# A change to a kernel

A Trainium2 kernel in raw Bass. Each change is traced through the code before it is run; then its result is given, and at the end why.

## The inputs

From the reference program:

~~~python
kernel_name = 'mk_decoder_postln_d1_seqx_r2_4d4750'
~~~

The reference program's inputs, by name, type and shape:

~~~text
x: float32 [16, 256, 512]
ctx_1024: float32 [16, 256, 512]
mask_BxSxS2_ik1: int32 [16, 256, 256]
L0_attn_Wq: float32 [1024, 512]
L0_attn_bq: float32 [1024]
L0_attn_Wk: float32 [1024, 512]
L0_attn_bk: float32 [1024]
L0_attn_Wv: float32 [1024, 512]
L0_attn_bv: float32 [1024]
L0_attn_Wo: float32 [512, 1024]
L0_attn_bo: float32 [512]
L0_xattn_Wv: float32 [512, 64]
L0_xattn_Wk: float32 [512, 64]
L0_xattn_Wq: float32 [512, 64]
L0_xattn_Wo: float32 [64, 512]
L0_xattn_bo: float32 [512]
L0_ffn_gate_weight: float32 [32, 512]
L0_ffn_gate_up_proj: float32 [32, 768, 512]
L0_ffn_down_proj: float32 [32, 512, 384]
~~~

## The kernel

This version passes the check below. Parts that the changes do not touch are left out, as marked.

~~~python
import concourse.bass as bass
from concourse import mybir
from contextlib import ExitStack
F32 = mybir.dt.float32
F16 = mybir.dt.float16
I32 = mybir.dt.int32
ALU = mybir.AluOpType
ACT = mybir.ActivationFunctionType
AX = mybir.AxisListType
P = 128
B, S, D = 16, 256, 512
N = B * S
# ... lines 13 to 15 left out
EC = E // P
TT = S // P
NX, TOP, CAP, F = 32, 8, 512, 384
FC = F // P
CC = CAP // P
# ... lines 21 to 29 left out
def count(b, per, c=0):
    return b * per + c
def past(eng, sem, value):
    if isinstance(value, int) and value <= 0:
        return
    eng.wait_ge(sem, value)
def wait_apart(eng, sem, value, held, times):
    if not isinstance(value, int):
        value = eng.snap(eng.to_reg(value))
    eng.wait_ge(held, times)
    past(eng, sem, value)
def build(nc, xT, x_rows, ctxT, mask, wqT, wkT, wvT, woT, bq, bk, bv, bo,
          x_wv, x_wk, x_wq, x_wo, x_bo, gateT, wguT, wdnT, out):
    ctx = ExitStack()
    with ctx:
# ... lines 45 to 62 left out
        before = sb("before", [P, P], F16)
# ... lines 64 to 94 left out
        stats1 = sb("stats1", [P, TT, 6])
        mv1 = sb("mv1", [P, TT, 2])
        ve1 = sb("ve1", [P, TT])
# ... lines 98 to 108 left out
        k2 = sb("k2", [XD, 2, S], F16)
# ... lines 110 to 176 left out
        HX = NX // 2
        s_const = sem("s_const")
# ... lines 179 to 189 left out
        v_mm, v_hi, v_lo = sem("v_mm"), sem("v_hi"), sem("v_lo")
        pv_mm, o_hi, o_lo = sem("pv_mm"), sem("o_hi"), sem("o_lo")
        wo_mm, xb_done = sem("wo_mm"), sem("xb_done")
        ln1, ln1_rstd, x1_done, x1b_done = sem("ln1"), sem("ln1_rstd"), sem("x1_done"), sem("x1b_done")
        x1t_mm, x1t_hi, x1t_lo = sem("x1t_mm"), sem("x1t_hi"), sem("x1t_lo")
        ct_hi, ct_lo = sem("ct_hi"), sem("ct_lo")
        kv_mm, kv_hi, kv_lo = sem("kv_mm"), sem("kv_hi"), sem("kv_lo")
# ... lines 197 to 202 left out
        ln2, ln2_rstd, x2_done = sem("ln2"), sem("ln2_rstd"), sem("x2_done")
        st_x2 = sem("st_x2")
        x2t_mm, x2t_done = sem("x2t_mm"), sem("x2t_done")
        gate_mm, rt_exp, rt = sem("gate_mm"), sem("rt_exp"), sem("rt")
        pos_mm, oh_done, slot_mm, slot_done = sem("pos_mm"), sem("oh_done"), sem("slot_mm"), sem("slot_done")
# ... lines 208 to 216 left out
        st_zero = sem("st_zero")
        ld_acc = [sem("ld_acc0"), sem("ld_acc1")]
        ln3, ln3_rstd, out_done = sem("ln3"), sem("ln3_rstd"), sem("out_done")
        st_out = [sem("st_out0"), sem("st_out1")]
        RT = 27
# ... lines 222 to 234 stand in the diff
            return ap[bass.ds(b * S, S), :].rearrange("(t p) n -> p t n", p=P)
        block = ctx.enter_context(nc.Block())
        @block.sync
        def _(sp):
            def weight(n, dst, src):
# ... lines 240 to 258 left out
                sp.dma_start(stage[:, 0, k * DC * XD:(k + 1) * DC * XD].rearrange("p (c n) -> p c n", c=DC),
                             src.rearrange("(c p) n -> p c n", p=P)).then_inc(ld_w[0], 16)
            weight(5, stage[0:XD, 1, 0:D], x_wo)
            def load_expert(e, k):
                sp.dma_start(stage[:, k, 0:WGU].rearrange("p (c f) -> p c f", c=DC),
# ... lines 264 to 270 stand in the diff
                    sp.dma_start(xt32[:, :, :], xT[:, cols(r)].rearrange("(c p) n -> p c n", p=P)).then_inc(ld_x, 16)
                if tail:
                    t = r - 1
                    if isinstance(r, int) and r == 1:
                        sp.wait_ge(w_split_hi, SETUP)
# ... lines 276 to 281 left out
                    past(sp, ln1, count(t, 7))
# ... lines 283 to 288 left out
                if isinstance(r, int) and r == 1:
                    load_expert(0, 0)
            rounds(sp, work)
            sp.wait_ge(slot_mm, B * 2)
# ... lines 293 to 299 left out
            with sp.Fori(0, NX - 3, 2) as e:
# ... lines 301 to 315 left out
            with sp.Fori(0, N // GR - 3, 2) as g:
# ... lines 317 to 325 left out
        def _(pe):
# ... lines 327 to 332 left out
            def qk_pair(b, j):
                if j == 0:
                    pe.wait_ge(xt_lo, count(b, 1, 1))
                if isinstance(b, int) and b == 0 and j == 0:
# ... lines 337 to 343 left out
            def scores(b, j):
# ... lines 345 to 347 left out
                for n, (a, c) in enumerate(PARTS):
                    for t in range(TT):
                        for h in range(2):
                            hp = slice(h * DK, (h + 1) * DK)
                            mm = pe.matmul(ps_s[h][:, t * S:(t + 1) * S],
                                           qk[hp, j % 2, a, t * P:(t + 1) * P], qk[hp, j % 2, c, S:2 * S],
# ... lines 354 to 368 stand in the diff
            def turn(b, j):
                pe.wait_ge(p_done, count(b, EC, j + 1))
                past(pe, pt_lo, count(b, 2 * EC, 2 * j))
                for h in range(2):
                    for c in range(2):
                        for t in range(TT):
                            mm = pe.transpose(ps_t[h][:, c * S + t * P:c * S + (t + 1) * P],
                                              probs[:, j % 2, h, t, c * P:(c + 1) * P], ident[:, :])
# ... lines 377 to 384 stand in the diff
                        for h in range(2):
                            mm = pe.matmul(ps_o[h * DK:(h + 1) * DK, 0:S],
                                           v[:, a, i, (2 * j + h) * DK:(2 * j + h + 1) * DK],
                                           pT[:, j % 2, c, h, i * S:(i + 1) * S],
                                           start=(n == 0 and i == 0), stop=(n == 2 and i == 1),
                                           skip_group_check=True)
                mm.then_inc(pv_mm, 1)
            def project(b, t, route):
                if t == 0:
                    if isinstance(b, int) and b == 0:
# ... lines 395 to 410 stand in the diff
                    mm = pe.transpose(into[:, c * P:(c + 1) * P], x1[:, t, c * P:(c + 1) * P], ident[:, :])
                mm.then_inc(x1t_mm, 1)
            def ctx_kv(b, head):
# ... lines 414 to 419 stand in the diff
                                  lambda a, i: ct[:, a, i, t * P:(t + 1) * P], lambda c, i: wx[:, c, 2, i, :], DC)
                mm.then_inc(kv_mm, 1)
            def cross_q(b):
                pe.wait_ge(x1t_lo, count(b, TT, TT))
                split_mm(ps_x[0:XD, 0:S], lambda a, i: wx[:, a, 0, i, :], lambda c, i: x1T[:, c, i, :], DC)\
                    .then_inc(q2_mm, 1)
            def cross_scores(b):
                pe.wait_ge(q2_lo, count(b, 1, 1))
                pe.wait_ge(s_const, N_CONST)
                for t in range(TT):
                    mm = split_mm(ps_x[:, t * S:(t + 1) * S], lambda a, i: q2[:, a, t * P:(t + 1) * P],
                                  lambda c, i: k2[:, c, :], 1)
                mm.then_inc(s2_mm, 1)
            def cross_turn(b):
                pe.wait_ge(p2_done, count(b, 1, 1))
                for c in range(2):
                    for t in range(TT):
                        mm = pe.transpose(ps_x[:, c * S + t * P:c * S + (t + 1) * P],
                                          p2[:, t, c * P:(c + 1) * P], ident[:, :])
                mm.then_inc(t2_mm, 1)
# ... lines 440 to 443 left out
            def cross_project(b, t):
                if t == 0:
                    pe.wait_ge(o2_lo, count(b, 1, 1))
                else:
                    pe.wait_ge(ln2, count(b, 7, t))
# ... lines 449 to 550 stand in the diff
                pe.wait_ge(ew_lo_gu, count(e, 1, 1))
                for f in range(FC):
                    n = FC * k + f
                    past(pe, h_f32, count(e, FC, f - 1))
                    split_mm(ps_h[n % 2][0][:, :], lambda a, i: ew_gu[:, k, a, i, f * P:(f + 1) * P],
# ... lines 556 to 585 left out
            with pe.Fori(1, NX // 2 - 1) as m:
# ... lines 587 to 591 left out
        def _(act):
# ... lines 593 to 605 left out
            def qk_out(b, j):
                past(act, s_mm, count(b, EC, j - 1))
                act.wait_ge(qk_mm, count(b, EC, j + 1))
                for w in range(2):
                    at = slice(w * S, (w + 1) * S)
                    nc.scalar.activation(qk32[:, j % 2, at], ps_qk[:, at], ACT.Identity,
                                         bias=bqkv[:, w, j:j + 1], scale=1.0 / W_SCALE)
                    ins = nc.scalar.activation(qk[:, j % 2, 0, at], ps_qk[:, at], ACT.Identity,
                                               bias=bqkv[:, w, j:j + 1], scale=1.0 / W_SCALE)
                ins.then_inc(qk_hi, 1)
            def heads_out(b, j):
# ... lines 617 to 619 left out
                act.wait_ge(pv_mm, count(b, EC, j + 1))
# ... lines 621 to 624 left out
            def exps(b, j):
                past(act, t_mm, count(b, 2 * EC, 2 * j - 2))
                act.wait_ge(s_negd, count(b, EC, j + 1))
                for h in range(2):
                    for t in range(TT):
                        n = 2 * h + t
                        ins = nc.scalar.activation(probs[:, j % 2, h, t, :], ps_s[h][:, t * S:(t + 1) * S], ACT.Exp,
                                                   bias=s_neg[:, j % 2, n:n + 1], scale=SCORE,
# ... lines 633 to 641 stand in the diff
            def turned_hi(b, j):
                past(act, pv_mm, count(b, EC, j - 1))
                for h in range(2):
                    act.wait_ge(t_mm, count(b, 2 * EC, 2 * j + h + 1))
                    nc.scalar.activation(pT[:, j % 2, 0, h, :], ps_t[h][:, :], ACT.Copy,
                                         scale=P_SCALE).then_inc(pt_hi, 1)
            def x1_hi(b, t):
                act.wait_ge(x1t_mm, count(b, TT, t + 1))
                past(act, q2_mm, count(b, 1))
                nc.scalar.activation(x1T[:, 0, :, t * P:(t + 1) * P],
                                     (ps_v, ps_x)[t][:, :].rearrange("p (c n) -> p c n", c=DC), ACT.Copy).then_inc(x1t_hi, 1)
            def split_ctx(b):
                act.wait_ge(ld_ctx, count(b, 16, 16))
                past(act, kv_mm, count(b, 1))
                nc.scalar.activation(ct[:, 0, :, :], ct32[:, :, :], ACT.Copy).then_inc(ct_hi, 1)
            def kv2_hi(b):
                act.wait_ge(kv_mm, count(b, 1, 1))
                past(act, pv2_mm, count(b, 1))
                nc.scalar.activation(k2[:, 0, :], ps_v[0:XD, 0:S], ACT.Copy, scale=1.0 / W_SCALE).then_inc(kv_hi, 1)
                nc.scalar.activation(v2[:, 0].rearrange("p t n -> p (t n)"), ps_v[:, S:S + TT * XD], ACT.Copy,
                                     scale=1.0 / W_SCALE).then_inc(kv_hi, 1)
            def q2_high(b):
                act.wait_ge(q2_mm, count(b, 1, 1))
                past(act, s2_mm, count(b, 1))
                nc.scalar.activation(q2[:, 0, :], ps_x[0:XD, 0:S], ACT.Copy, scale=1.0 / W_SCALE).then_inc(q2_hi, 1)
            def exp2(b):
                act.wait_ge(s2_dve, count(b, 3, 3))
                for t in range(TT):
                    ins = nc.scalar.activation(p2[:, t, :], p2[:, t, :], ACT.Exp, bias=n2[:, t:t + 1],
                                               accum_out=den2[:, t:t + 1])
                ins.then_inc(e2_done, 1)
            def turned2_hi(b):
                act.wait_ge(t2_mm, count(b, 1, 1))
                past(act, pv2_mm, count(b, 1))
                nc.scalar.activation(p2T[:, 0].rearrange("p c n -> p (c n)"), ps_x[:, :], ACT.Copy,
                                     scale=P_SCALE).then_inc(t2_hi, 1)
            def o2_high(b):
                act.wait_ge(pv2_mm, count(b, 1, 1))
                past(act, out2_mm, count(b, TT))
                nc.scalar.activation(o2[:, 0, :], ps_x[0:XD, 0:S], ACT.Copy, scale=1.0 / P_SCALE).then_inc(o2_hi, 1)
# ... lines 682 to 687 left out
            def x2_turned(b, t):
                act.wait_ge(x2t_mm, count(b, TT, t + 1))
                past(act, gate_mm, count(b, 1))
                nc.scalar.activation(x2T[:, :, t * P:(t + 1) * P],
                                     ps_x[:, :].rearrange("p (c n) -> p c n", c=DC), ACT.Copy).then_inc(x2t_done, 1)
            def gate_exp(b):
                act.wait_ge(rt, count(b, RT, 3))
                for t in range(TT):
# ... lines 696 to 770 stand in the diff
                    weights_hi(0, 0, W0 + 32)
            rounds(act, work)
            def tokens_hi(e):
                past(act, u_mm, count(e, FC))
                for c in range(CC):
# ... lines 776 to 800 left out
            with act.Fori(1, NX // 2 - 1) as m:
# ... lines 802 to 806 left out
        def _(dve):
# ... lines 808 to 835 left out
                                      AX.X, ALU.max).then_inc(s_maxd, 1)
                dve.wait_ge(s_maxd, count(b, 2 * EC, 2 * j + 2))
                vec.tensor_scalar(s_neg[:, j % 2, :], s_max[:, j % 2, :], -SCORE, None, ALU.mult).then_inc(s_negd, 1)
            def row_scales(b, j):
                past(dve, p_done, count(b, EC, j - 1))
# ... lines 841 to 847 stand in the diff
            def turned_lo(b, j):
                for h in range(2):
                    dve.wait_ge(pt_hi, count(b, 2 * EC, 2 * j + h + 1))
                    low(pT[:, j % 2, 1, h, :], ps_t[h][:, :], pT[:, j % 2, 0, h, :], P_SCALE).then_inc(pt_lo, 1)
            def residual1(b, t):
                dve.wait_ge(wo_mm, count(b, TT, t + 1))
                if t == 0:
                    dve.wait_ge(xb_done, count(b, 1, 1))
                    past(dve, x1b_done, count(b, 1))
                    past(dve, ln2, count(b, 7))
                vec.scalar_tensor_tensor(out=z[:, t, :], in0=ps_x[:, :], scalar=1.0 / W_SCALE, in1=xr[:, t, :],
                                         op0=ALU.mult, op1=ALU.add).then_inc(ln1, 1)
            def moments(b, rows, stats, mv, ve, ln, before_it):
# ... lines 861 to 869 left out
            def norm1(b):
                for t in range(TT):
                    if t == 0:
                        dve.wait_ge(ln1_rstd, count(b, 1, 1))
                        past(dve, x2_done, count(b, TT))
                    vec.tensor_scalar(x1[:, t, :], z[:, t, :], mv1[:, t, 0:1], rstd1[:, t:t + 1],
                                      ALU.subtract, ALU.mult).then_inc(x1_done, 1)
            def x1_lo(b, t):
                dve.wait_ge(x1t_hi, count(b, TT, t + 1))
                low(x1T[:, 1, :, t * P:(t + 1) * P], (ps_v, ps_x)[t][:, :].rearrange("p (c n) -> p c n", c=DC),
                    x1T[:, 0, :, t * P:(t + 1) * P]).then_inc(x1t_lo, 1)
            def split_ctx(b):
                dve.wait_ge(ct_hi, count(b, 1, 1))
                low(ct[:, 1, :, :], ct32[:, :, :], ct[:, 0, :, :]).then_inc(ct_lo, 1)
            def kv2_lo(b):
                dve.wait_ge(kv_hi, count(b, 2, 2))
                low(k2[:, 1, :], ps_v[0:XD, 0:S], k2[:, 0, :], 1.0 / W_SCALE).then_inc(kv_lo, 1)
                low(v2[:, 1].rearrange("p t n -> p (t n)"), ps_v[:, S:S + TT * XD],
                    v2[:, 0].rearrange("p t n -> p (t n)"), 1.0 / W_SCALE).then_inc(kv_lo, 1)
            def q2_low(b):
                dve.wait_ge(q2_hi, count(b, 1, 1))
                low(q2[:, 1, :], ps_x[0:XD, 0:S], q2[:, 0, :], 1.0 / W_SCALE).then_inc(q2_lo, 1)
# ... lines 892 to 911 left out
            def residual2(b, t):
# ... lines 913 to 915 left out
                vec.scalar_tensor_tensor(out=x1[:, t, :], in0=ps_x[:, :], scalar=1.0 / W_SCALE, in1=z[:, t, :],
                                         op0=ALU.mult, op1=ALU.add).then_inc(ln2, 1)
            def norm2(b):
                for t in range(TT):
                    if t == 0:
                        dve.wait_ge(ln2_rstd, count(b, 1, 1))
                        past(dve, x2t_mm, count(b, TT))
                        past(dve, st_x2, count(b, 32))
                    vec.tensor_scalar(x2[:, t, :], x1[:, t, :], mv2[:, t, 0:1], rstd2[:, t:t + 1],
                                      ALU.subtract, ALU.mult).then_inc(x2_done, 1)
            def step(b, n):
                past(dve, rt, count(b, RT, n))
            def gate_max(b):
                wait_apart(dve, gate_mm, count(b, 1, 1), s_constv, N_CONSTV)
                for t in range(TT):
                    vec.max(top_l[:, t, :], ps_gate[:, t, :]).then_inc(rt, 1)
                step(b, 2)
                vec.tensor_scalar(neg_l[:, :], top_l[:, :, 0], -1.0, None, ALU.mult).then_inc(rt, 1)
            def choose(b):
                by_row = lambda ap: ap.unsqueeze(2).to_broadcast([P, TT, NX])
                dve.wait_ge(rt_exp, count(b, 1, 1))
# ... lines 937 to 951 left out
                vec.reciprocal(w_rsum[:, :], w_sum[:, :]).then_inc(rt, 1)
                step(b, 13)
                vec.scalar_tensor_tensor(out=w32[:, :, :], in0=pr[:, :, :], scalar=G_SCALE, in1=by_row(w_rsum[:, :]),
                                         op0=ALU.mult, op1=ALU.mult).then_inc(rt, 1)
                step(b, 14)
# ... lines 957 to 965 stand in the diff
                                  thr[:, :].unsqueeze(1).to_broadcast([P, G, CC]), ALU.is_ge).then_inc(rt, 1)
                step(b, 18)
                vec.tensor_reduce(n_ge[:, :], ge[:, :, 1:CC], AX.X, ALU.add).then_inc(rt, 1)
                step(b, 19)
# ... lines 970 to 975 stand in the diff
                past(dve, slot_mm, count(b, 2))
                vec.tensor_scalar(said[:, :, 0, :], chosen[:, :, :], row1[:, 0:1], None, ALU.mult).then_inc(rt, 1)
                vec.tensor_tensor(said[:, :, 1, :].rearrange("p (t e) c -> p t e c", t=TT),
                                  chosen[:, :, :].rearrange("p (t e) c -> p t e c", t=TT),
                                  tile_no[:, :].unsqueeze(2).unsqueeze(3).to_broadcast([P, TT, NX, CC]), ALU.mult).then_inc(rt, 1)
                vec.tensor_tensor(said[:, :, 2, :], chosen[:, :, :], by_choice(w_hi[:, :, :]), ALU.mult).then_inc(rt, 1)
                vec.tensor_tensor(said[:, :, 3, :], chosen[:, :, :], by_choice(w_lo[:, :, :]), ALU.mult).then_inc(rt, 1)
                step(b, 24)
                vec.tensor_scalar(tile_no[:, :], tile_no[:, :], float(TT), None, ALU.add).then_inc(rt, 1)
            def slot_onehot(b, k, t):
                step(b, 20)
                past(dve, slot_mm, count(b, 2, k))
                vec.tensor_tensor(onehot[:, t, :, :], iota[:, :].unsqueeze(1).to_broadcast([P, HX, P]),
                                  pos_in[:, t * NX + k * HX:t * NX + (k + 1) * HX].unsqueeze(2).to_broadcast([P, HX, P]),
                                  ALU.is_equal).then_inc(oh_done, 1)
            def add_slots(b, k):
                dve.wait_ge(slot_mm, count(b, 2, k + 1))
                past(dve, slot_done, count(b, 2, k - 1))
                half = slots[:, k * HX:(k + 1) * HX, :, :].rearrange("p e a c -> p (e a c)")
                vec.tensor_tensor(half, half, ps_slot[:, :], ALU.add).then_inc(slot_done, 1)
            def weights_lo(e, k):
                dve.wait_ge(ew_hi, count(e, 1, 1))
# ... lines 998 to 1091 stand in the diff
            dve.wait_ge(ld_small, 96)
            dve.wait_ge(st_zero, 16)
            rounds(dve, work)
            dve.wait_ge(slot_done, B * 2)
            vec.scalar_tensor_tensor(out=tok[:, :, :], in0=slots[:, :, 1, :], scalar=float(P), in1=slots[:, :, 0, :],
                                     op0=ALU.mult, op1=ALU.add).then_inc(table, 1)
# ... lines 1098 to 1101 left out
            vec.tensor_tensor(tok[:, :, :], empty[:, :, :], spare[:, :].unsqueeze(1).to_broadcast([P, NX, CC]), ALU.mult)\
# ... lines 1103 to 1135 left out
            with dve.Fori(2, NX - 3, 2) as e:
# ... lines 1137 to 1162 left out
            with dve.Fori(1, N // (8 * P)) as m:
                final_pair(m, m * 2, count(m, 16, 16), count(m, 16))
        @block.gpsimd
        def _(pool):
# ... lines 1167 to 1178 left out
            gp.affine_select(out=ident[:, :], in_=ident[:, :], compare_op=ALU.not_equal, fill=1.0, base=0,
                             pattern=[[-1, P]], channel_multiplier=1).then_inc(s_const, 1)
            gp.affine_select(out=before_f32[:, :], in_=before_f32[:, :], compare_op=ALU.is_ge, fill=0.0, base=-1,
                             pattern=[[1, P]], channel_multiplier=-1).then_inc(s_const, 1)
            pool.wait_ge(s_constv, N_CONSTV)
            pool.dma_start(acc_rows[N:N + CAP, :].rearrange("(c p) n -> p c n", p=P),
                           slots[:, :, :, :].rearrange("p e a c -> p (e a c)").unsqueeze(1).to_broadcast([P, CC, D])).then_inc(st_zero, 16)
# ... lines 1186 to 1190 left out
            def normalise(b, j):
                pool.wait_ge(r_done, count(b, EC, j + 1))
                rows = probs[:, j % 2].rearrange("p h t k -> p (h t) k")
                gp.tensor_tensor(rows, rows, s_rden[:, j % 2, :].unsqueeze(2).to_broadcast([P, 4, S]), ALU.mult)\
                  .then_inc(p_done, 1)
            def heads_lo(b, j):
                pool.wait_ge(o_hi, count(b, EC, j + 1))
                gp.tensor_tensor(o[:, 1, j, :], o32[:, j % 2, :], o[:, 0, j, :], ALU.subtract).then_inc(o_lo, 1)
            def add_bias(b):
                pool.wait_ge(ld_row, count(b, 16, 16))
                gp.tensor_tensor(xr[:, :, :], xr[:, :, :], bo_row[:, :].unsqueeze(1).to_broadcast([P, TT, D]), ALU.add)\
# ... lines 1202 to 1208 left out
                gp.tensor_tensor(dst[:, :], ve[:, :], neg_half[:, 0:TT], ALU.pow).then_inc(done, 1)
            def add_bias2(b):
                pool.wait_ge(x1_done, count(b, TT, TT))
                gp.tensor_tensor(z[:, :, :], x1[:, :, :], xbo_row[:, :].unsqueeze(1).to_broadcast([P, TT, D]), ALU.add)\
                  .then_inc(x1b_done, 1)
            def normalise2(b):
# ... lines 1215 to 1228 stand in the diff
                if route:
                    normalise2(u)
                step(1)
                if tail:
                    add_bias(t)
                step(2)
# ... lines 1235 to 1249 stand in the diff
                at = bass.ds(e, 1)
                for dst, src in ((cur_from, idx_from), (cur_to, idx_to), (cur_w, w_slot)):
                    ins = gp.tensor_copy(dst[:, k, :], src[:, at, :].rearrange("p a c -> p (a c)"))
                    ins.then_inc(cur_done, 1)
            def gather(e, k):
                wait_apart(pool, cur_done, count(e, 3, 3), s_const, N_CONST)
# ... lines 1256 to 1273 left out
            pool.wait_ge(st_x2, B * 32)
            pool.wait_ge(st_zero, 16)
            pool.wait_ge(pt_lo, B * 2 * EC)
            pool.wait_ge(pv_mm, B * EC)
# ... lines 1278 to 1280 left out
            with pool.Fori(2, NX - 3, 2) as e:
# ... lines 1282 to 1288 left out
            with pool.Fori(0, N // (4 * P) - 1, 2) as g:
# ... lines 1290 to 1293 left out
def kernel(x, ctx_1024, mask_BxSxS2_ik1, L0_attn_Wq, L0_attn_bq, L0_attn_Wk, L0_attn_bk, L0_attn_Wv, L0_attn_bv,
# ... lines 1295 to 1316 left out
    return r.results[0]["out"].reshape(B, S, D)
~~~

## The check

Each version is built for the chip and then run in the instruction-level simulator with its race detector on. The run must end, and the outputs must be finite and agree with the reference within bounds. A version can fail by a data race, a semaphore race, a deadlock, NaN or inf, wrong values, a read of memory that it has not written, or a refusal by the build. The simulator fills memory that was never written with NaN and refuses most reads of bytes that still belong to an earlier tile.

## Change 1, to the kernel above

~~~diff
--- before.py
+++ after.py
@@ -222,13 +222,22 @@
         N_CONST, N_CONSTV = 12, 8
         SETUP = 6
         def rounds(eng, work):
-            work(0, True, False, False)
-            work(1, True, True, False)
-            work(2, True, True, True)
-            with eng.Fori(3, B) as r:
-                work(r, True, True, True)
-            work(B, False, True, True)
-            work(B + 1, False, False, True)
+            work(0, True, False, False, False)
+            work(1, True, True, False, False)
+            work(2, True, True, True, False)
+            work(3, True, True, True, True)
+            with eng.Fori(4, B) as r:
+                work(r, True, True, True, True)
+            work(B, False, True, True, True)
+            work(B + 1, False, False, True, True)
+            work(B + 2, False, False, False, True)
+        def pairs(b, head, tail):
+            def call(stage_of, j):
+                if j >= 0 and head:
+                    stage_of(b, j)
+                elif j < 0 and tail:
+                    stage_of(b - 1, j + EC)
+            return call
         def cols(r):
             return bass.ds(r * S, S)
         def rows_of(ap, b):
@@ -264,7 +273,7 @@
                              wguT[e].rearrange("(c p) f -> p c f", p=P)).then_inc(ld_w[k], 16)
                 sp.dma_start(stage[:, k, WGU:NW].rearrange("p (c n) -> p c n", c=FC),
                              wdnT[e].rearrange("(c p) n -> p c n", p=P)).then_inc(ld_w[k], 16)
-            def work(r, head, tail, route):
+            def work(r, head, tail, route, fill):
                 if head and not (isinstance(r, int) and r == 0):
                     sp.wait_ge(xt_hi, count(r, 1))
                     sp.wait_ge(xt_lo, count(r, 1))
@@ -354,15 +363,20 @@
                                            start=(n == 0 and t == 0), stop=(n == 2 and t == TT - 1),
                                            skip_group_check=True)
                 mm.then_inc(s_mm, 1)
-            def values(b, g, tail):
-                t, half = g // 2, g % 2
+            def values(b, g, tail, fill):
+                half, t = g // 2, g % 2
                 if isinstance(b, int) and b == 0 and g == 0:
                     pe.wait_ge(w_split_lo, 3)
-                if g == 0 and tail:
-                    past(pe, x1t_lo, count(b - 1, TT, -1))
-                    past(pe, slot_done, count(b - 2, 2))
+                if g == 0 and fill:
+                    pe.wait_ge(slot_done, count(b - 3, 2, 1))
+                elif g == 0 and tail:
+                    past(pe, kv_lo, count(b - 1, 2))
                 if g:
                     pe.wait_ge(v_lo, count(b, 4, g))
+                if g == 2 and fill:
+                    pe.wait_ge(slot_done, count(b - 3, 2, 2))
+                if g == 3 and tail:
+                    pe.wait_ge(x1t_lo, count(b - 1, TT, 1))
                 split_mm(ps_v[:, :],
                          lambda a, i: xt[:, a, i, t * P:(t + 1) * P],
                          lambda c, i: wqkv[:, 2, c, i, half * 512:(half + 1) * 512], DC).then_inc(v_mm, 1)
@@ -377,8 +391,8 @@
                     mm.then_inc(t_mm, 1)
             def weigh(b, j):
                 past(pe, o_hi, count(b, EC, j))
-                if j == 0:
-                    pe.wait_ge(v_lo, count(b, 4, 4))
+                if j in (0, EC // 2):
+                    pe.wait_ge(v_lo, count(b, 4, 2 if j == 0 else 4))
                 pe.wait_ge(pt_lo, count(b, 2 * EC, 2 * j + 2))
                 for n, (a, c) in enumerate(PARTS):
                     for i in range(2):
@@ -395,16 +409,20 @@
                         pe.wait_ge(w_split_lo, SETUP)
                     pe.wait_ge(o_lo, count(b, EC, EC))
                     if route:
-                        pe.wait_ge(ln2, count(b - 1, 7, TT))
+                        pe.wait_ge(x2t_done, count(b - 1, TT, TT))
                 else:
                     pe.wait_ge(ln1, count(b, 7, t))
+                    if route:
+                        pe.wait_ge(rt_exp, count(b - 1, 1, 1))
                 split_mm(ps_x[:, :], lambda a, i: o[:, a, i, t * P:(t + 1) * P],
                          lambda c, i: wo[:, c, i, :], EC).then_inc(wo_mm, 1)
-            def turn_x1(b, t, route):
+            def turn_x1(b, t, head, route, fill):
                 pe.wait_ge(x1_done, count(b, TT, t + 1))
-                if t == 0:
-                    pe.wait_ge(kv_lo, count(b, 2, 2))
-                elif route:
+                if t == 0 and head:
+                    pe.wait_ge(v_lo, count(b + 1, 4, 3))
+                elif t == 0 and fill:
+                    pe.wait_ge(slot_done, count(b - 2, 2, 2))
+                elif t and route:
                     pe.wait_ge(rt, count(b - 1, RT, 20))
                 into = (ps_v, ps_x)[t]
                 for c in range(DC):
@@ -414,6 +432,8 @@
                 pe.wait_ge(ct_lo, count(b, 1, 1))
                 if head:
                     pe.wait_ge(v_lo, count(b + 1, 4, 4))
+                else:
+                    pe.wait_ge(x1t_lo, count(b, TT, 1))
                 split_mm(ps_v[0:XD, 0:S], lambda a, i: wx[:, a, 1, i, :], lambda c, i: ct[:, c, i, :], DC)
                 for t in range(TT):
                     mm = split_mm(ps_v[:, S + t * XD:S + (t + 1) * XD],
@@ -449,102 +469,87 @@
                 pe.wait_ge(s_const, N_CONST)
                 split_mm(ps_x[:, :], lambda a, i: o2[:, a, t * P:(t + 1) * P], lambda c, i: wxo[:, c, :], 1)\
                     .then_inc(out2_mm, 1)
-            def turn_x2(b, t, tail):
+            def turn_x2(b, t):
                 pe.wait_ge(x2_done, count(b, TT, t + 1))
                 if t:
                     pe.wait_ge(x2t_done, count(b, TT, t))
-                elif tail:
-                    pe.wait_ge(ln1, count(b + 1, 7, TT))
                 for c in range(DC):
                     mm = pe.transpose(ps_x[:, c * P:(c + 1) * P], x2[:, t, c * P:(c + 1) * P], ident[:, :])
                 mm.then_inc(x2t_mm, 1)
-            def gate(b):
+            def gate(b, tail):
                 pe.wait_ge(x2t_done, count(b, TT, TT))
+                if tail:
+                    pe.wait_ge(ln1, count(b + 1, 7, 1))
                 for t in range(TT):
                     for c in range(DC):
                         mm = pe.matmul(ps_gate[:, t, :], x2T[:, c, t * P:(t + 1) * P], gate_w[:, c, :],
                                        start=(c == 0), stop=(c == DC - 1))
                 mm.then_inc(gate_mm, 1)
-            def positions(b):
+            def positions(b, tail):
                 pe.wait_ge(rt, count(b, RT, 11))
+                if tail:
+                    pe.wait_ge(ln1, count(b + 1, 7, TT))
                 for t in range(TT):
                     pe.matmul(ps_pos[:, t * NX:(t + 1) * NX], before[:, :], sel[:, t, :], start=True, stop=False)
                     mm = pe.matmul(ps_pos[:, t * NX:(t + 1) * NX], ones[:, :], sel_sum[:, t, :],
                                    start=False, stop=True)
                 mm.then_inc(pos_mm, 1)
-            def fill_slots(b, k):
+            def fill_slots(b, k, head):
                 pe.wait_ge(oh_done, count(b, 2 * TT, TT * (k + 1)))
+                past(pe, slot_done, count(b, 2, k))
                 if k == 0:
                     pe.wait_ge(rt, count(b, RT, 26))
-                past(pe, slot_done, count(b, 2, k))
+                    pe.wait_ge(kv_lo, count(min(b + 2, B) if isinstance(b, int) else b + 2, 2))
+                elif head:
+                    pe.wait_ge(v_lo, count(b + 3, 4, 2))
                 for e in range(HX):
                     for t in range(TT):
                         mm = pe.matmul(ps_slot[:, e * 16:(e + 1) * 16], onehot[:, t, e, :],
                                        said[:, t * NX + k * HX + e, :, :].rearrange("p a c -> p (a c)"),
                                        start=(t == 0), stop=(t == TT - 1))
                 mm.then_inc(slot_mm, 1)
-            def work(r, head, tail, route):
-                b, t, u = r, r - 1, r - 2
-                def pair(stage_of, j):
-                    if j >= 0 and head:
-                        stage_of(b, j)
-                    elif j < 0 and tail:
-                        stage_of(t, j + EC)
-                def step(s, between=None):
+            def work(r, head, tail, route, fill):
+                b, t, u, f = r, r - 1, r - 2, r - 3
+                pair = pairs(r, head, tail)
+                def step(s, between=()):
                     pair(scores, s - 2)
                     pair(turn, s - 3)
-                    if between:
-                        between()
+                    for on, run in between:
+                        if on:
+                            run()
                     pair(weigh, s - 4)
                     if head:
                         qk_pair(b, s)
-                step(0)
-                if route:
-                    cross_turn(u)
-                step(1)
+                step(0, [(fill, lambda: fill_slots(f, 0, head))])
+                if head:
+                    values(b, 0, tail, fill)
+                step(1, [(route, lambda: cross_turn(u))])
                 if route:
                     cross_weigh(u)
-                step(2)
-                if route:
-                    cross_project(u, 0)
                 if head:
-                    values(b, 0, tail)
+                    values(b, 1, tail, fill)
+                step(2, [(route, lambda: cross_project(u, 0)), (fill, lambda: fill_slots(f, 1, head))])
                 if route:
                     cross_project(u, 1)
                 step(3)
+                if route:
+                    turn_x2(u, 0)
                 if head:
-                    values(b, 1, tail)
-                if tail:
-                    project(t, 0, route)
+                    values(b, 2, tail, fill)
+                if route:
+                    turn_x2(u, 1)
+                step(4, [(tail, lambda: project(t, 0, route))])
+                if route:
+                    gate(u, tail)
+                step(5, [(tail, lambda: project(t, 1, route))])
+                if route:
+                    positions(u, tail)
+                step(6, [(tail, lambda: turn_x1(t, 0, head, route, fill)), (tail, lambda: turn_x1(t, 1, head, route, fill))])
                 if head:
-                    values(b, 2, tail)
-                if tail:
-                    project(t, 1, route)
-                if head:
-                    values(b, 3, tail)
-                if route:
-                    turn_x2(u, 0, tail)
-                    turn_x2(u, 1, tail)
-                step(4)
-                if route:
-                    gate(u)
-                if tail:
-                    ctx_kv(t, head)
-                step(5)
-                if tail:
-                    turn_x1(t, 0, route)
-                if route:
-                    positions(u)
-                step(6, lambda: turn_x1(t, 1, route) if tail else None)
-                if tail:
-                    cross_q(t)
-                if route:
-                    fill_slots(u, 0)
-                step(7)
+                    values(b, 3, tail, fill)
+                step(7, [(tail, lambda: cross_q(t)), (tail, lambda: ctx_kv(t, head))])
                 if tail:
                     cross_scores(t)
-                if route:
-                    fill_slots(u, 1)
             rounds(pe, work)
             def up_gate(e, k):
                 pe.wait_ge(xg_lo, count(e, CC, CC))
@@ -633,9 +638,9 @@
                                                    accum_out=s_den[:, j % 2, n:n + 1])
                 ins.then_inc(e_done, 1)
             def values_hi(b, g):
-                t, half = g // 2, g % 2
-                if g == 0:
-                    past(act, pv_mm, count(b, EC))
+                half, t = g // 2, g % 2
+                if t == 0:
+                    past(act, pv_mm, count(b, EC, half * EC // 2 - EC // 2))
                 act.wait_ge(v_mm, count(b, 4, g + 1))
                 nc.scalar.activation(v[:, 0, t, half * 512:(half + 1) * 512], ps_v[:, :], ACT.Copy,
                                      scale=1.0 / W_SCALE).then_inc(v_hi, 1)
@@ -696,75 +701,55 @@
                     ins = nc.scalar.activation(ex[:, t, :], ps_gate[:, t, :], ACT.Exp, bias=neg_l[:, t:t + 1],
                                                accum_out=den_l[:, t:t + 1])
                 ins.then_inc(rt_exp, 1)
-            def work(r, head, tail, route):
+            def work(r, head, tail, route, fill):
                 b, t, u = r, r - 1, r - 2
-                def pair(stage_of, j):
-                    if j >= 0 and head:
-                        stage_of(b, j)
-                    elif j < 0 and tail:
-                        stage_of(t, j + EC)
-                def step(s, between=None):
+                pair = pairs(r, head, tail)
+                def step(s, between=(), first=()):
                     pair(turned_hi, s - 3)
+                    for on, run in first:
+                        if on:
+                            run()
                     pair(exps, s - 2)
-                    if between:
-                        between()
+                    for on, run in between:
+                        if on:
+                            run()
                     pair(heads_out, s - 4)
+                    if head:
+                        qk_out(b, s)
                 if head and not (isinstance(r, int) and r == 0):
                     split_x(b)
                 if isinstance(r, int) and r == 0:
                     act.wait_ge(ld_small, 96)
-                step(0)
-                if route:
-                    exp2(u)
-                if head:
-                    qk_out(b, 0)
-                if route:
-                    turned2_hi(u)
-                step(1)
-                if head:
-                    qk_out(b, 1)
-                if route:
-                    o2_high(u)
-                step(2)
-                if head:
-                    qk_out(b, 2)
-                step(3)
+                step(0, first=[(route, lambda: exp2(u))])
                 if head:
                     values_hi(b, 0)
-                    qk_out(b, 3)
+                step(1, [(route, lambda: turned2_hi(u))])
+                if route:
+                    o2_high(u)
+                if head:
                     values_hi(b, 1)
-                if tail:
-                    split_ctx(t)
+                step(2)
+                step(3)
+                if route:
+                    x2_turned(u, 0)
                 if head:
                     values_hi(b, 2)
-                    values_hi(b, 3)
                 if isinstance(r, int) and r == 0:
                     high(3, flat(wo[:, 0]), stage[:, 1, 0:4096], 32)
                     high(4, wx[:, 0].rearrange("p k c n -> p (k c n)"), stage[:, 0, 0:3 * DC * XD], 32 + 48)
                     high(5, wxo[:, 0, :], stage[0:XD, 1, 0:D], 48)
                 if route:
-                    x2_turned(u, 0)
                     x2_turned(u, 1)
                 step(4)
-                if head:
-                    qk_out(b, 4)
                 if route:
                     gate_exp(u)
                 if tail:
-                    kv2_hi(t)
+                    split_ctx(t)
                 step(5)
+                step(6, [(tail, lambda: x1_hi(t, 0)), (tail, lambda: x1_hi(t, 1))])
                 if head:
-                    qk_out(b, 5)
-                if tail:
-                    x1_hi(t, 0)
-                step(6, lambda: x1_hi(t, 1) if tail else None)
-                if head:
-                    qk_out(b, 6)
-                if tail:
-                    q2_high(t)
-                step(7)
-                if head:
-                    qk_out(b, 7)
+                    values_hi(b, 3)
+                step(7, [(tail, lambda: q2_high(t)), (tail, lambda: kv2_hi(t))])
                 if isinstance(r, int) and r == B:
                     act.wait_ge(qk_mm, B * EC)
                     act.wait_ge(v_mm, B * 4)
@@ -841,7 +826,7 @@
                 dve.wait_ge(e_done, count(b, EC, j + 1))
                 vec.reciprocal(s_rden[:, j % 2, :], s_den[:, j % 2, :]).then_inc(r_done, 1)
             def values_lo(b, g):
-                t, half = g // 2, g % 2
+                half, t = g // 2, g % 2
                 cs = slice(half * 512, (half + 1) * 512)
                 dve.wait_ge(v_hi, count(b, 4, g + 1))
                 low(v[:, 1, t, cs], ps_v[:, :], v[:, 0, t, cs], 1.0 / W_SCALE).then_inc(v_lo, 1)
@@ -957,9 +942,8 @@
                 vec.tensor_copy(w_hi[:, :, :], w32[:, :, :]).then_inc(rt, 1)
                 step(b, 15)
                 vec.tensor_tensor(w_lo[:, :, :], w32[:, :, :], w_hi[:, :, :], ALU.subtract).then_inc(rt, 1)
-            def tell(b):
-                G = TT * NX
-                by_choice = lambda ap: ap.rearrange("p t e -> p (t e)").unsqueeze(2).to_broadcast([P, G, CC])
+            G = TT * NX
+            def places(b):
                 dve.wait_ge(pos_mm, count(b, 1, 1))
                 vec.tensor_tensor(sel_sum[:, 0, :], sel_sum[:, 1, :], sel[:, 1, :], ALU.add).then_inc(rt, 1)
                 vec.tensor_tensor(ge[:, :, 1:CC + 1], ps_pos[:, :].unsqueeze(2).to_broadcast([P, G, CC]),
@@ -970,6 +954,8 @@
                 vec.scalar_tensor_tensor(out=pos_in[:, :], in0=n_ge[:, :], scalar=-float(P), in1=ps_pos[:, :],
                                          op0=ALU.mult, op1=ALU.add).then_inc(rt, 1)
                 vec.tensor_tensor(in_chunk[:, :, :], ge[:, :, 0:CC], ge[:, :, 1:CC + 1], ALU.subtract).then_inc(rt, 1)
+            def tell(b):
+                by_choice = lambda ap: ap.rearrange("p t e -> p (t e)").unsqueeze(2).to_broadcast([P, G, CC])
                 step(b, 21)
                 vec.tensor_tensor(chosen[:, :, :], in_chunk[:, :, :], by_choice(sel[:, :, :]), ALU.mult).then_inc(rt, 1)
                 step(b, 22)
@@ -998,94 +984,73 @@
                 past(dve, y_mm, count(e, CC, -CC))
                 low(ew[:, k, 1, 0:WGU], stage[:, k, 0:WGU], ew[:, k, 0, 0:WGU], W_SCALE).then_inc(ew_lo_gu, 1)
                 low(ew[:, k, 1, WGU:NW], stage[:, k, WGU:NW], ew[:, k, 0, WGU:NW], W_SCALE).then_inc(ew_lo_dn, 1)
-            def work(r, head, tail, route):
-                b, t, u = r, r - 1, r - 2
-                def pair(stage_of, j):
-                    if j >= 0 and head:
-                        stage_of(b, j)
-                    elif j < 0 and tail:
-                        stage_of(t, j + EC)
-                def step_in(s):
+            def work(r, head, tail, route, fill):
+                b, t, u, f = r, r - 1, r - 2, r - 3
+                pair = pairs(r, head, tail)
+                def step(s, between=()):
                     pair(maxima, s - 2)
                     pair(turned_lo, s - 3)
-                def step_out(s):
+                    for on, run in between:
+                        if on:
+                            run()
                     pair(row_scales, s - 2)
                 if route:
                     masked(u)
                 if head and not (isinstance(r, int) and r == 0):
                     split_x(b)
-                step_in(0)
-                step_out(0)
+                step(0, [(fill, lambda: add_slots(f, 0)), (fill, lambda: slot_onehot(f, 1, 0))])
                 if route:
                     row_scales2(u)
+                if head:
+                    values_lo(b, 0)
+                step(1, [(fill, lambda: slot_onehot(f, 1, 1))])
+                if route:
                     turned2_lo(u)
-                step_in(1)
-                step_out(1)
-                if route:
                     o2_low(u)
-                step_in(2)
-                step_out(2)
+                if head:
+                    values_lo(b, 1)
+                step(2)
                 if route:
                     residual2(u, 0)
+                if fill:
+                    add_slots(f, 1)
+                if route:
                     residual2(u, 1)
                     moments(u, x1, stats2, mv2, ve2, ln2, ln2_rstd)
-                step_in(3)
-                if head:
-                    values_lo(b, 0)
-                step_out(3)
-                if route:
-                    norm2(u)
-                if head:
-                    values_lo(b, 1)
-                if tail:
-                    residual1(t, 0)
-                    split_ctx(t)
+                step(3, [(route, lambda: norm2(u))])
                 if head:
                     values_lo(b, 2)
-                if tail:
-                    residual1(t, 1)
-                    moments(t, z, stats1, mv1, ve1, ln1, ln1_rstd)
-                if head:
-                    values_lo(b, 3)
                 if isinstance(r, int) and r == 0:
                     low_w(3, flat(wo[:, 1]), stage[:, 1, 0:4096], flat(wo[:, 0]))
                     low_w(4, wx[:, 1].rearrange("p k c n -> p (k c n)"), stage[:, 0, 0:3 * DC * XD],
                           wx[:, 0].rearrange("p k c n -> p (k c n)"))
                     low_w(5, wxo[:, 1, :], stage[0:XD, 1, 0:D], wxo[:, 0, :])
-                step_in(4)
-                step_out(4)
+                step(4)
                 if tail:
-                    norm1(t)
+                    residual1(t, 0)
                 if route:
                     gate_max(u)
                 if tail:
-                    kv2_lo(t)
-                if route:
-                    choose(u)
-                step_in(5)
-                step_out(5)
+                    split_ctx(t)
+                step(5, [(route, lambda: choose(u))])
+                if tail:
+                    residual1(t, 1)
+                    moments(t, z, stats1, mv1, ve1, ln1, ln1_rstd)
+                    norm1(t)
+                if route:
+                    places(u)
+                step(6, [(route, lambda: tell(u))])
                 if tail:
                     x1_lo(t, 0)
-                if route:
-                    tell(u)
-                step_in(6)
-                if tail:
                     x1_lo(t, 1)
-                if route:
-                    slot_onehot(u, 0, 0)
-                step_out(6)
-                if route:
-                    slot_onehot(u, 0, 1)
+                if head:
+                    values_lo(b, 3)
+                step(7, [(route, lambda: slot_onehot(u, 0, 0))])
                 if tail:
                     q2_low(t)
-                step_in(7)
-                if route:
-                    add_slots(u, 0)
-                    slot_onehot(u, 1, 0)
-                step_out(7)
-                if route:
-                    slot_onehot(u, 1, 1)
-                    add_slots(u, 1)
+                    kv2_lo(t)
+                if route:
+                    slot_onehot(u, 0, 1)
                 if isinstance(r, int) and r == B:
                     weights_lo(0, 0)
             dve.wait_ge(s_constv, N_CONSTV)
@@ -1215,14 +1180,12 @@
                 pool.wait_ge(r2_done, count(b, 1, 1))
                 gp.tensor_tensor(p2[:, :, :], p2[:, :, :], rden2[:, :].unsqueeze(2).to_broadcast([P, TT, S]), ALU.mult)\
                   .then_inc(p2_done, 1)
-            def work(r, head, tail, route):
+            def work(r, head, tail, route, fill):
                 b, t, u = r, r - 1, r - 2
+                pair = pairs(r, head, tail)
                 def step(s):
-                    for stage_of, j in ((heads_lo, s - 4), (normalise, s - 2)):
-                        if j >= 0 and head:
-                            stage_of(b, j)
-                        elif j < 0 and tail:
-                            stage_of(t, j + EC)
+                    pair(normalise, s - 2)
+                    pair(heads_lo, s - 4)
                     if head:
                         qk_low(b, s)
                 step(0)
@@ -1235,15 +1198,14 @@
                 if route:
                     rstd(u, ln2, rstd2, ve2, ln2_rstd, x2_done)
                 step(3)
+                step(4)
+                step(5)
                 if tail:
                     rstd(t, ln1, rstd1, ve1, ln1_rstd, x1_done)
-                step(4)
-                if tail:
                     add_bias2(t)
-                step(5)
+                step(6)
                 if tail:
                     mask_rows(t)
-                step(6)
                 step(7)
             rounds(pool, work)
             def columns(e, k):
~~~

### Trace

1. Hunks in order.
- `rounds`: adds a `fill` stage (f = r-3), `Fori(4, B)`, a last round B+2, a shared `pairs`. SP `work` changes its signature only.
- PE `values`: `half, t` swapped; new waits on `slot_done`, `kv_lo`, `x1t_lo` for `ps_v`.
- `weigh`: `v_lo` wait split into j=0 and j=EC//2.
- `project`, `turn_x1`, `ctx_kv`, `turn_x2`, `gate`, `positions`, `fill_slots`: waits moved for `ps_x`, `ps_v`, `ps_gate`, `ps_pos`, `ps_slot`.
- `work` reordered on PE, ACT, DVE, Pool. ACT `values_hi`: new `pv_mm` wait. DVE: `tell` split into `places` and `tell`.

The allocation lines are left out. The waits treat `ps_slot` as sharing with `ps_v`, and `ps_gate`, `ps_pos` with `ps_x`. Eight steps a round give EC = 8.

2. `ps_v` users in PE order, round r: fill0(f), values0, values1, fill1(f), values2, turn_x1(t,0), values3, ctx_kv(t).
- fill0 waits `kv_lo` 2(f+2) = 2(r-1). At r=3 that is 4, the `kv2_lo` of batches 0 and 1, done in round 2. At r=18, f=15, `min(17,16)` gives 32, the full total.
- values0 waits `slot_done` 2f+1; with no fill it waits `kv_lo` 2(b-1), which is 0 at b=1 and 2 at b=2.
- fill1 waits `v_lo` 4r+2; values2 waits `slot_done` 2f+2; turn_x1(0) waits `v_lo` 4r+3; values3 waits `x1t_lo` 2t+1; ctx_kv waits `v_lo` 4r+4.
- r=16: turn_x1(15,0) waits `slot_done` count(13,2,2) = 28; ctx_kv waits `x1t_lo` 31.
Every writer waits for the DVE read that ends the previous use, except values0 at b=1, whose wait is skipped: there `weigh(0,4)`'s `v_lo` 4 stands ahead of it on PE.

3. `ps_x` users in PE order: cross_turn, cross_weigh, cross_project 0 and 1, turn_x2 0 and 1, project0, gate, project1, positions, turn_x1(1), cross_q, cross_scores.
- `turn_x2(u,0)` lost its `ln1` wait; `x2_done` comes from `norm2`, behind `ln2_rstd`, behind both `residual2`.
- project0 waits `x2t_done` 2u+2; gate waits `ln1` 7t+1; project1 waits `rt_exp` u+1, and `gate_exp` itself waited `rt` +3, past `gate_max`.
- positions waits `ln1` 7t+2; turn_x1(1) waits `rt` +20. In `places`: `sel_sum` 17, `ge` 18, `n_ge` 19, `pos_in` 20, the last reader of `ps_pos`.
- cross_q waits `x1t_lo` 2t+2. The chain holds.

4. `v`. Is half 0 overwritten while batch b-1 still reads it? `values_hi(b,0)` waits `pv_mm` 8b-4: heads 0 to 3 of b-1 are finished, and those read columns (2j+h)·DK below 512. `values_hi(b,2)` waits 8b, all of b-1. `weigh` j=0 needs `v_lo` 4b+2, both token tiles of half 0; j=4 needs 4b+4, and runs in step 0 of the next round. Correct mapping on PE, ACT and DVE.

5. Routing buffers across the new round boundary. `slot_onehot(u,0,·)` in step 7 waits `slot_mm` 2u, fill1(u-1), done in step 2. `slot_onehot(f,1,·)` waits 2f+1 and `step(f,20)`. `oh_done` order per batch stays (0,0),(0,1),(1,0),(1,1). `places(u)` rewrites `pos_in` in step 5. Its readers `slot_onehot(f,1,·)` feed fill1, whose `slot_done` PE waits for at values2, before `positions(u)` raises `pos_mm`. `said` is guarded by `past(dve, slot_mm, count(b, 2))`. Closed.

6. `k2`, `v2`, `q2`, `p2`. `kv2_hi(t)` now follows `q2_high(t)` on ACT. `k2[:,0]` was read by `cross_scores(t-1)`: `q2_high` waits `s2_mm` t, and `kv2_hi` waits `pv2_mm` t. The overwrite is safe.

7. Who orders the read of `k2` for batch t? `cross_scores` holds two waits: `pe.wait_ge(q2_lo, count(b, 1, 1))` and `s_const`. It reads `k2[:, c, :]`. In the passing version `turn_x1(b,0)` had `pe.wait_ge(kv_lo, count(b, 2, 2))` ahead of `cross_scores` on the PE stream; the diff deletes that line.
The `kv_lo` waits left on PE: `values` waits 2(b-1) and fill0 waits 2(r-1), both at the round's start, covering batch t-1 only.
Round 1, t=0: PE step 7 issues `cross_q(0)`, `ctx_kv(0)`, `weigh(1,3)`, `qk_pair(1,7)`, then `cross_scores(0)`.
- `q2_lo` ≥ 1: DVE runs `q2_low(0)` then `kv2_lo(0)`, so `q2_lo` is raised before `k2[:,1]` is written. On ACT `q2_hi` precedes `kv2_hi`.
- `weigh(1,3)` waits `o_hi` 11 (`heads_out` of step 6), `pt_lo` 16 (`turned_lo(1,4)` pair index: 16+2·3+2 = 24, from `turned_lo(1,3)` in step 6). Correction: the value is 24, still earlier than `kv2_lo`.
- `qk_pair(1,7)`: its remaining waits are left out. In this round ACT issues `qk_out(1,7)` only after this matmul, and Pool's `qk_low(1,7)` follows that, so any satisfiable wait names a `qk_out` or `qk_low` of step 6 or earlier, before `kv2_hi(0)` in ACT order.
DVE's `kv2_lo(0)` increments only `kv_lo`, and after it DVE issues nothing PE waits for before `cross_scores(0)`. Nothing orders the writes of `k2[:,0]` and `k2[:,1]` against the matmul reads. At t=0 those bytes have never been written under this name.

8. Which failure shows: race or unwritten read? After `q2_mm`, ACT runs `q2_high`, DVE `q2_low`. PE meanwhile runs `ctx_kv` (DC=4 chunks × 3 parts × 3 groups = 36 matmuls), `weigh` (12) and `qk_pair` (two projections). ACT's `kv2_hi` and DVE's `kv2_lo` start once `kv_mm` lands, so they overlap `weigh` and `qk_pair` and most likely finish first. The read then finds written data with no ordering edge. If PE arrives earlier, the read is of unwritten `k2`.

9. Deadlock before that point? Round 0: values0 has no chain, ACT `values_hi(0,0)` waits `pv_mm` -4, skipped by `past`. values2 after step 3 needs `v_lo` 2, from DVE after step 1. values3 needs `v_lo` 3, after DVE step 3; the `low_w` block follows it. Round 1: project(0,0) in step 4 needs `o_lo` 8: `heads_lo(0,7)` in Pool step 3, from `heads_out` in ACT step 3, from `weigh(0,7)` in PE step 3. `residual1(0,1)`, moments, Pool `rstd` after Pool step 5, whose `qk_low(1,5)` needs `qk_pair(1,5)`, issued after project1 with no dependence on `norm1`. ACT step 6: `exps(1,4)` needs `maxima(1,4)`, after `norm1`; `scores(1,4)` precedes turn_x1. `x1_hi` then `values_hi(1,3)`, with values3 waiting `x1t_lo` 1 from DVE after step 6. ACT `split_ctx` now comes after step 4, before ctx_kv. No cycle in the printed waits.

10. Later rounds, briefly. Round 2: DVE `masked(u)` leads, needing `s2_mm` from round 1. ACT `exp2` sits before `exps` in step 0. Round 3: `add_slots(f,0)` needs fill0, which needs `oh_done` 2 from the end of round 2. Round 18: `slot_done` reaches 32, `slot_mm` 32. No new operand kinds; `min` is guarded by `isinstance`.

11. Weighing. The one fault found is the missing `kv_lo` edge before `cross_scores`. The edge is absent on every schedule and is met in round 1, ahead of any later-round hazard. The detector should report the unordered `k2` write and read; an unwritten read is the second possibility, depending on timing. Forecast: a data race on `k2`.

Verdict before the run: it fails with a data race (chance of passing: 5 in 100).

### Result

The version failed with a data race.

~~~text
RaceCondition: Single-core race (core 0)
READ(k2) without proper synchronization with prior op WRITE(k2) which is Activation instruction #185, but this READ is only synchronized with Activation instructions through #184.
Prior Instruction I-5693 : ACT Activation wait:S[kv_mm]>=1 out=[dt.float16@k2_set:[[512, 64], [1, 256]]] in=[dt.float32@bank1_set:[[512, 64], [1, 256]], 0, 0.00390625, 0] func=ActivationFunctionType.Copy  update:S[kv_hi]++1
Current Instruction I-1420 :  PE Matmult wait:S[s_const]>=12 out=[dt.float32@bank7_set:[[512, 128], [1, 256]]] in=[dt.float16@k2_set:[[512, 64], [1, 256]], dt.float16@q2_set:[[512, 64], [1, 128]]] start_tensor_calc=True stop_tensor_calc=False tile_size=(64, 128) tile_position=(0, 0) 
~~~

## Trying a fix

Step 7 found it: k2's write, ACT #185 (wait kv_mm>=1), is kv2_hi(0); the Matmult is in cross_scores. It needs kv_lo at 2(b+1). Also, project(t,1) awaits gate_exp(u), queued behind heads_out(b,0), which must follow that project's reads of o; gate_exp moves ahead.

~~~diff
--- before.py
+++ after.py
@@ -446,4 +446,5 @@
             def cross_scores(b):
                 pe.wait_ge(q2_lo, count(b, 1, 1))
+                pe.wait_ge(kv_lo, count(b, 2, 2))
                 pe.wait_ge(s_const, N_CONST)
                 for t in range(TT):
@@ -741,7 +742,5 @@
                 if route:
                     x2_turned(u, 1)
-                step(4)
-                if route:
-                    gate_exp(u)
+                step(4, [(route, lambda: gate_exp(u))])
                 if tail:
                     split_ctx(t)
~~~

kv2_lo follows kv_hi, so the wait covers both halves of k2 and v2; ctx_kv precedes it on PE, so no cycle. The guard of o in heads_out is left out, likely on wo_mm; with it, round 2 would deadlock. gate_exp needs gate_max, which needs residual1(t,0) and exps(b,2), never heads_out(b,0). Left-out waits in qk_pair, heads_out and mask_rows remain the risk. Chance of passing: 80 in 100.

The patched version passed the check.

The run confirms the missing `kv_lo` edge; the patched version was not run on a chip. The wait cures the race, though `count(b, 2, 1)` would do for `k2`: the second increment follows the write of `v2`, which the `kv_lo` waits in `values` and `fill_slots` at the start of the next round already cover. Moving `gate_exp` rests on a guess at left-out lines of `heads_out`; no run showed that deadlock or tested that hunk alone.

## Why change 1 failed

The rule comes from the Trainium skill, "Trainium Architecture — The Big Picture": the engines run in parallel and are ordered only by semaphores. In the passing kernel `pe.wait_ge(kv_lo, count(b, 2, 2))`, placed in `turn_x1` for `ps_v`, also protected the reads of `k2` further down PE's stream.

On a chip nothing holds the matmul back either: if PE arrives first it reads unwritten keys, or the previous batch's (not run).

The trace in hindsight. Step 7 decided it. Its "`pt_lo` 16" was corrected in place to 24. Step 5's "`slot_done` PE waits for at values2" holds only with `head`; in rounds 16 and 17 `values` is not issued, and the `oh_done` wait in `fill_slots` closes that case. Step 4's "heads 0 to 3" is a miscount: `pv_mm` 8b-4 covers pairs j = 0 to 3, which are heads 0 to 7; its conclusion stands. Step 9's "values0 has no chain" passes over the printed `pe.wait_ge(w_split_lo, 3)` in round 0. The result settles step 8's doubt: the race is reported, not an unwritten read. Steps 2 and 3 guessed the PSUM sharing from waits. Step 3 also leaned on the unprinted `moments`, step 4 on `DK`, step 7 on part of `qk_pair`, and step 8's 36 on `split_mm`. Step 9 did not follow `o`: `heads_out(b,0)` precedes `gate_exp(u)` on ACT, while `project(t,1)` now reads `o` only after `rt_exp`. A left-out guard there would likely close a cycle from round 2 on. The failing run stopped in round 1, so it does not settle this, and the patched version had already moved `gate_exp`.

To carry over. When a reschedule of a raw Bass kernel deletes, moves or replaces a wait, whatever buffer it was written for, list every later access in that engine's stream that it also covered. For each, find a remaining wait that orders it, directly or through a chain of waits, after the other engine's access in the new order.
